# A change to a kernel

A Trainium2 kernel in raw Bass. Each change is traced through the code before it is run; then its result is given, and at the end why.

## The inputs

From the reference program:

~~~python
kernel_name = 'mk_seq_preln_d1_jaxref_r8_f4f777'
_drawn_inputs = setup_inputs
def setup_inputs(seed: int=0):
    np.random.seed(seed)
    _w = jnp.asarray
    def _L0_attn_setup():
        import jax, jax.numpy as jnp
        import numpy as np
        import math
        D = 128
        H = 16
        HEAD_D = D // H
        T = 256
        B = 4
        key = jax.random.key(seed)
        k1, k2, k3 = jax.random.split(key, 3)
        x = jax.random.normal(k1, (B, T, D), dtype=jnp.float32)
        w_attn = jax.random.normal(k2, (D, D + 2 * HEAD_D), dtype=jnp.float32) * (1.0 / math.sqrt(D))
        w_proj = jax.random.normal(k3, (D, D), dtype=jnp.float32) * (1.0 / math.sqrt(D))
        return {'x': x, 'w_attn': w_attn, 'w_proj': w_proj}
    _L0_attn_in = _L0_attn_setup()
    def _L0_ffn_setup():
        import jax, jax.numpy as jnp
        import numpy as np
        DIM = 128
        HEADS = 8
        NUM_EXPERTS = 8192
        NUM_KEYS = 32
        DIM_KEY = 64
        TOPK = 16
        def _rmsnorm(v, g):
            scale = jnp.sqrt(jnp.asarray(v.shape[-1], v.dtype))
            n = jnp.maximum(jnp.linalg.norm(v, axis=-1, keepdims=True), 1e-12)
            return v / n * g * scale
        key = jax.random.key(seed)
        ks = jax.random.split(key, 6)
        B, N = (2, 64)
        x = jax.random.normal(ks[0], (B, N, DIM), dtype=jnp.float32)
        gamma = jnp.ones((DIM,), dtype=jnp.float32)
        wq = jax.random.normal(ks[1], (2 * HEADS * DIM_KEY, DIM), dtype=jnp.float32) * 0.02
        keys = jax.random.normal(ks[2], (HEADS, NUM_KEYS, 2, DIM_KEY), dtype=jnp.float32) * 0.02
        table_down = jax.random.normal(ks[3], (NUM_EXPERTS, DIM), dtype=jnp.float32) * 0.02
        table_up = jax.random.normal(ks[4], (NUM_EXPERTS, DIM), dtype=jnp.float32) * 0.02
        return {'x': x, 'gamma': gamma, 'wq': wq, 'keys': keys, 'table_down': table_down, 'table_up': table_up}
    _L0_ffn_in = _L0_ffn_setup()
    _d = {'L0_attn_x': _L0_attn_in['x'], 'L0_attn_w_attn': _L0_attn_in['w_attn'], 'L0_attn_w_proj': _L0_attn_in['w_proj'], 'L0_ffn_gamma': _L0_ffn_in['gamma'], 'L0_ffn_wq': _L0_ffn_in['wq'], 'L0_ffn_keys': _L0_ffn_in['keys'], 'L0_ffn_table_down': _L0_ffn_in['table_down'], 'L0_ffn_table_up': _L0_ffn_in['table_up']}
    _x0 = _d['L0_attn_x']
    _d['L0_attn_x'] = jax.random.normal(jax.random.fold_in(jax.random.key(seed), 1), (16, 256, 128), dtype=_x0.dtype)
    del _x0
    return _d
def setup_inputs(seed=0):
    import zlib
    import numpy as np
    out = dict(_drawn_inputs(seed))
    spreads = {'L0_ffn_gamma': (1.0, 0.6)}
    factors = {'L0_ffn_wq': 8.0, 'L0_ffn_keys': 8.0, 'L0_ffn_table_down': 8.0, 'L0_ffn_table_up': 8.0}
    for name, (base, spread) in spreads.items():
        noise = np.random.default_rng([zlib.crc32(name.encode()), seed]).standard_normal(out[name].shape)
        drawn = base * np.exp(spread * noise) if base else spread * noise
        out[name] = jnp.asarray(drawn.astype(out[name].dtype))
    for name, factor in factors.items():
        out[name] = (out[name] * factor).astype(out[name].dtype)
    return out
~~~

## The kernel

This version passes the check below. Parts that the changes do not touch are left out, as marked.

~~~python
import concourse.bass as bass
from concourse import mybir
from contextlib import ExitStack
FP32 = mybir.dt.float32
BF16 = mybir.dt.bfloat16
FP16 = mybir.dt.float16
ALU = mybir.AluOpType
ACT = mybir.ActivationFunctionType
AX = mybir.AxisListType
P = 128
BATCHES, T, D = 16, 256, 128
TILES = T // P
H, HD = 16, 8
FH, KEYS, DK = 8, 32, 64
EXPERTS = KEYS * KEYS
CH = EXPERTS // P
TOPK = 16
LISTS = 2 * FH
LN_EPS = 1e-5
MASKED = -float(2 ** 100)
LOWEST = -3.0e38
SIM_PEAK = float(2 ** 15)
# ... lines 23 to 25 left out
RANKED = 8
NEAR_BLOCKS = ((0, 2, 1, 7), (2, 2, 1, 4))
# ... lines 28 to 30 left out
RANK_X, RANK_Y = 23, 31
BANK = 512
MAX_STEPS = 12
# ... lines 34 to 36 left out
def held(eng, value):
    return value if isinstance(value, int) else eng.to_reg(value)
def build(nc, x, w_attn, w_proj, gamma, wq, keys, down, up, consts, out):
    ctx = ExitStack()
    with ctx:
        def sb(name, shape, dt=FP32):
            return ctx.enter_context(nc.sbuf_tensor(name, shape, dt))
        raised = {}
        def signal(name, per_batch=1):
            sem = ctx.enter_context(nc.semaphore(name))
            raised[sem] = per_batch
            return sem
        def at(sem, batch, n):
            return batch * raised[sem] + n
        def every(sem, batch):
            return at(sem, batch, raised[sem])
# ... lines 53 to 113 left out
        ranked = sb("ranked", [P, TILES, FH, RANK_Y + RANKED + 1])
        best = ranked[:, :, :, 0:TOPK]
# ... lines 116 to 118 left out
        size = sb("size", [P, TILES, FH])
        cut = sb("cut", [P, TILES, FH])
        shifted = sb("shifted", [P, TILES, FH, TOPK])
        exps = sb("exps", [P, TILES, FH, TOPK])
# ... lines 123 to 136 left out
        misc = [ctx.enter_context(nc.psum_tensor(f"misc{n}", [P, BANK], FP32)) for n in range(2)]
# ... lines 138 to 165 left out
        max_scores = signal("max_scores", MAX_STEPS)
        max_kept = signal("max_kept", MAX_STEPS)
# ... lines 168 to 171 left out
        att_scores = signal("att_scores", MAX_STEPS)
        att_probs = signal("att_probs", MAX_STEPS)
# ... lines 174 to 181 left out
        ln2_step = signal("ln2_step", 6)
        scale2_made = signal("scale2_made")
        xn_made = signal("xn_made", 2)
        xn_tp = signal("xn_tp")
        xn_t_made = signal("xn_t_made")
        sim_made = signal("sim_made", 2)
        sim_kept = signal("sim_kept", 2)
        unit_step = signal("unit_step", 6)
        norms_made = signal("norms_made")
        sim_high = signal("sim_high", 2)
        sim_low = signal("sim_low", 2)
        piece_tp = signal("piece_tp", 2)
        piece_t_made = signal("piece_t_made", 2)
        hidden = signal("hidden", 2)
# ... lines 196 to 204 stand in the diff
        total_made = signal("total_made", 2)
        log_made = signal("log_made", 2)
        lse_step = signal("lse_step", 2)
        scores_made = signal("scores_made", TILES * FH)
        prob_made = signal("prob_made", TILES * FH)
        prob_masked = signal("prob_masked", TILES * FH)
        acc_added = signal("acc_added", TILES * (FH - 1))
        late_added = signal("late_added", FH - 1)
        x2_copied = signal("x2_copied", 16)
        x2_moved = signal("x2_moved", 16)
        xn_kept_in = signal("xn_kept_in", 16)
        acc_tp = signal("acc_tp", 2)
        gated = signal("gated", 2)
        down_made = signal("down_made", 2)
# ... lines 219 to 231 left out
        def _(eng):
            x_v = x.rearrange("b (j p) d -> b p j d", p=P)
            out_v = out.rearrange("b (j p) d -> b p j d", p=P)
            def load_x(b):
                value = held(eng, at(xhat_made, b, 0))
                if later(b):
                    eng.wait_ge(setup_dve, 1)
                    eng.wait_ge(xhat_made, value)
                eng.dma_start(xin[:, :, :], x_v[b]).then_inc(x_in, 16)
            def load_residual(b):
                value = held(eng, at(x2_made, b, 0))
                if later(b):
                    eng.wait_ge(setup_dve, 1)
                    eng.wait_ge(x2_made, value)
                eng.dma_start(xres[:, :, :], x_v[b]).then_inc(xres_in, 16)
            def store_pieces(b):
                value = held(eng, every(qk_high, b))
                read = held(eng, at(stack_in, b, 0))
                eng.wait_ge(qk_high, value)
                eng.wait_ge(qk_middle, value)
                eng.wait_ge(qk_low, value)
# ... lines 253 to 256 left out
            def look_ahead(b):
                used = held(eng, at(max_scores, b, 0))
                stored = held(eng, every(scratch_in, b))
# ... lines 260 to 270 left out
            def stack_pieces(b):
                used = held(eng, at(att_scores, b, 0))
                stored = held(eng, every(scratch_in, b))
# ... lines 274 to 282 left out
            def place_max_row(b):
                value = held(eng, every(max_t_made, b))
                used = held(eng, at(att_scores, b, 0))
                eng.wait_ge(max_t_made, value)
# ... lines 287 to 290 left out
            def age_x2(b):
                copied = held(eng, every(x2_copied, b))
                read = held(eng, at(fin_made, b, 0))
# ... lines 294 to 297 left out
            def copy_x2(b):
                made = held(eng, every(x2_made, b))
                moved = held(eng, at(x2_moved, b, 0))
                eng.wait_ge(x2_made, made)
                if later(b):
                    eng.wait_ge(x2_moved, moved)
                eng.dma_start(x2_kept[:, :, :], x2[:, :, :]).then_inc(x2_copied, 16)
            def keep_xn(b):
                made = held(eng, every(xn_t_made, b))
                used = held(eng, at(hidden, b, 0))
# ... lines 308 to 311 left out
            def store(b):
                value = held(eng, every(fin_made, b))
                eng.wait_ge(setup_dve, 1)
                eng.wait_ge(fin_made, value)
# ... lines 316 to 327 left out
                eng.wait_ge(stack_cleared, 4)
                eng.dma_start(k_stack[STACK:STACK + 1, :], ones_row).then_inc(ones_in, 16)
                store_pieces(0)
                look_ahead(0)
                stack_pieces(0)
                load_residual(0)
                load_x(2)
                store_pieces(1)
                look_ahead(1)
                place_max_row(0)
                stack_pieces(1)
                store_pieces(2)
                look_ahead(2)
                place_max_row(1)
# ... lines 342 to 353 stand in the diff
                    stack_pieces(i + 2)
                    place_max_row(i + 2)
                if p:
                    store_pieces(i + 3)
                    look_ahead(i + 3)
                if d:
                    store(i - 1)
            schedule(eng, prologue, iteration)
            eng.wait_ge(out_stored, every(out_stored, BATCHES - 1))
        @block.gpsimd
        def _(eng):
            def make_xhat(b):
                eng.wait_ge(ln1_step, every(ln1_step, b))
                if later(b):
# ... lines 368 to 371 left out
                eng.tensor_tensor(xhat[:, :, :], xin[:, :, :], mv1[:, :, 0:1].broadcast_to([P, TILES, D]),
# ... lines 373 to 375 left out
                eng.tensor_tensor(xhat[:, :, :], xhat[:, :, :], rstd1[:, :].unsqueeze(2).broadcast_to([P, TILES, D]),
                                  ALU.mult).then_inc(xhat_made, 1)
# ... lines 378 to 385 left out
            def make_xn(b):
                eng.wait_ge(ln2_step, every(ln2_step, b))
                if later(b):
                    eng.wait_ge(xn_made, at(xn_made, b, 0))
                if later(b):
                    eng.wait_ge(xn_tp, at(xn_tp, b, 0))
                eng.tensor_tensor(scale2[:, :], bounded[:, :], half_neg[:, :], ALU.pow).then_inc(scale2_made, 1)
                value = held(eng, every(scale2_made, b))
                eng.wait_ge(setup_pool, 1)
                eng.wait_ge(scale2_made, value)
                for j in range(TILES):
                    eng.tensor_scalar(xn[:, j, :], x2[:, j, :], mv2[:, j, 0:1], scale2[:, j:j + 1],
                                      ALU.subtract, ALU.mult).then_inc(xn_made, 1)
# ... lines 399 to 405 left out
            def add_head(b, j, h):
# ... lines 407 to 414 left out
                eng.tensor_tensor(acc[:, j, :], so_far, prob[:, j * FH + h, :], ALU.add).then_inc(acc_added, 1)
            def prologue():
                eng.memset(half_neg[:, :], -0.5).then_inc(setup_pool, 1)
                eng.memset(v_blocks[:, :, :], 0.0).then_inc(setup_pool, 1)
                eng.memset(one_blocks[:, :], 0.0).then_inc(setup_pool, 1)
                eng.memset(all_ones[:, :], 1.0).then_inc(setup_pool, 1)
                eng.wait_ge(setup_pool, 4)
                eng.memset(one_blocks[:, :].rearrange("p (m w) -> p m w", m=4)[:, :, 0:HD],
                           1.0).then_inc(setup_pool, 1)
                make_xhat(0)
                make_xhat(1)
                qk_low_piece(0)
                qk_low_piece(1)
                make_xhat(2)
                eng.wait_ge(unit_step, 3)
                eng.tensor_tensor(unit_inv[:, :], unit[:, :], half_neg[:, 0:1], ALU.pow).then_inc(unit_step, 1)
                make_xn(0)
                sim_low_piece(0, 0)
# ... lines 433 to 442 stand in the diff
                if a:
                    sim_low_piece(i + 1, 0)
                    sim_low_piece(i + 1, 1)
                if f:
                    add_head(i, 0, 3)
                if p:
                    qk_low_piece(i + 3)
                if f:
                    for h in range(4, FH):
                        add_head(i, 0, h)
                if f and a:
                    for h in range(1, FH):
                        add_head(i, 1, h)
            schedule(eng, prologue, iteration)
        @block.scalar
        def _(eng):
            def xhat_back(b):
# ... lines 460 to 462 left out
                eng.activation(xhat_t[:, :], misc[0][:, 0:T], ACT.Copy).then_inc(xhat_t_made, 1)
            def qk_high_piece(b):
# ... lines 465 to 469 left out
                eng.activation(qk_piece[:, 0, :], misc[1][:, :], ACT.Copy).then_inc(qk_high, 1)
# ... lines 471 to 473 left out
            def v_back(b):
# ... lines 475 to 477 left out
                eng.activation(v_next[:, :, :], misc[0][:, 0:TILES * HD].rearrange("p (j e) -> p j e", e=HD),
                               ACT.Copy).then_inc(v_next_made, 1)
            def copy_v(b):
# ... lines 481 to 485 left out
                eng.activation(v_blocks[:, :, :].rearrange("p j (m w) -> p j m w", m=4)[:, :, :, 0:HD],
                               v_next[:, :, :].unsqueeze(2).broadcast_to([P, TILES, 4, HD]),
# ... lines 488 to 499 left out
            def max_back(b):
# ... lines 501 to 503 left out
                eng.activation(max_t[:, :], misc[0][0:H * TILES, 0:P], ACT.Copy).then_inc(max_t_made, 1)
            def att_exp(b, u):
# ... lines 506 to 512 left out
                eng.activation(dst, att[u % 2][:, :], ACT.Exp, scale=float(HD) ** -0.5).then_inc(att_probs, 1)
            def invert_sums(b):
# ... lines 515 to 517 left out
                eng.activation(y_t[:, :], misc[0][:, T:2 * T], ACT.Ln).then_inc(y_log, 1)
                eng.wait_ge(y_log, every(y_log, b))
                eng.activation(y_t[:, :], y_t[:, :], ACT.Exp, scale=-1.0).then_inc(y_inverse, 1)
            def xn_back(b):
# ... lines 522 to 525 left out
                eng.activation(xn_t[:, :], misc[0][:, 0:T], ACT.Copy).then_inc(xn_t_made, 1)
            def sim_back(b, j):
                eng.wait_ge(sim_made, at(sim_made, b, j + 1))
                if later(b):
                    eng.wait_ge(key_step, at(key_step, b, 0))
                    eng.wait_ge(sim_low, at(sim_low, b, 0))
                eng.activation(sim[:, j, :], misc[1 - j][:, :], ACT.Copy).then_inc(sim_kept, 1)
# ... lines 533 to 538 left out
            def pieces_back(b, j):
                eng.wait_ge(piece_tp, at(piece_tp, b, j + 1))
                if later(b):
                    eng.wait_ge(scores_made, at(scores_made, b, 0))
                eng.activation(pieces_t[:, j, :, :].rearrange("p h t -> p (h t)"),
                               misc[0][:, :].bitcast(FP16), ACT.Copy).then_inc(piece_t_made, 1)
# ... lines 545 to 552 left out
            def best_exp(b, j):
# ... lines 554 to 556 left out
                eng.activation(exps[:, j, :, :].rearrange("p h k -> p (h k)"),
                               shifted[:, j, :, :].rearrange("p h k -> p (h k)"), ACT.Exp,
# ... lines 559 to 562 left out
            def pair_probs(b, j, h):
                g = j * FH + h
                if h == 0:
                    eng.wait_ge(lse_step, at(lse_step, b, j + 1))
                eng.wait_ge(scores_made, at(scores_made, b, g + 1))
                if later(b):
                    eng.wait_ge(acc_added, at(acc_added, b - 1, j * (FH - 1) + max(h, 1)))
                elif g == 0:
                    eng.wait_ge(setup_dve, 3)
                    eng.wait_ge(norms_made, 1)
                eng.activation(prob[:, g, :], score[g % BUFS][:, :], ACT.Exp, bias=neg_lse[:, j, h:h + 1],
                               scale=unit[:, :]).then_inc(prob_made, 1)
            def prologue():
# ... lines 576 to 582 left out
                for u in range(MAX_STEPS):
# ... lines 584 to 588 left out
                for u in range(MAX_STEPS):
# ... lines 590 to 592 left out
                for u in range(MAX_STEPS):
                    max_scores_back(1, u)
                xn_back(0)
                sim_back(0, 0)
                sim_back(0, 1)
# ... lines 598 to 604 left out
            def iteration(i, d, f, a, m, p):
                if a:
                    for u in range(MAX_STEPS):
# ... lines 608 to 612 left out
                    invert_sums(i + 1)
                if m:
                    copy_v(i + 2)
                    max_scores_back(i + 2, 0)
                    max_scores_back(i + 2, 1)
                if f:
                    best_exp(i, 0)
                if m:
                    for u in range(2, 5):
                        max_scores_back(i + 2, u)
                if f:
                    pieces_back(i, 0)
                if m:
                    for u in range(5, 9):
# ... lines 627 to 633 stand in the diff
                if a:
                    xn_back(i + 1)
                if f and not a:
# ... lines 637 to 652 stand in the diff
                if a:
                    sim_high_piece(i + 1, 1)
                if p:
                    xhat_back(i + 3)
                if f:
                    pair_probs(i, 0, 4)
                if p:
                    qk_high_piece(i + 3)
                    v_back(i + 3)
                if f:
                    pair_probs(i, 0, 5)
                    pair_probs(i, 0, 6)
                if p:
                    qk_middle_piece(i + 3)
                if f:
                    pair_probs(i, 0, 7)
                if m:
                    max_back(i + 2)
                if f:
                    for h in range(FH):
                        pair_probs(i, 1, h)
            schedule(eng, prologue, iteration)
        @block.vector
        def _(eng):
            def ln1(b):
# ... lines 678 to 680 left out
                value = held(eng, at(ln1_step, b, TILES))
                if later(b):
                    eng.wait_ge(setup_dve, 1)
                eng.wait_ge(ln1_step, value)
# ... lines 685 to 689 left out
                eng.tensor_scalar(ln_tmp[:, :], mv1[:, :, 1], LN_EPS, None, ALU.add).then_inc(ln1_step, 1)
            def qk_remainder(b):
# ... lines 692 to 695 left out
                eng.tensor_tensor(qk_rest[:, :], misc[1][:, :], qk_piece[:, 0, :],
                                  ALU.subtract).then_inc(qk_rest_made, 1)
            def fold_max(b, first, last):
                if first == 0:
                    eng.wait_ge(max_kept, every(max_kept, b))
                    eng.tensor_tensor(halves[0][:, :, 1, :], late_scores[:, :, 0:P], late_scores[:, :, P:T],
                                      ALU.max).then_inc(max_step, 1)
                for n in range(max(first, 1), min(last, 5)):
                    eng.wait_ge(max_step, at(max_step, b, n))
                    wide = halves[n - 1][:, :, :, :].rearrange("p h j k -> p (h j) k")
                    half = wide.shape[2] // 2
                    eng.tensor_tensor(halves[n][:, :, :, :].rearrange("p h j k -> p (h j) k"), wide[:, :, 0:half],
                                      wide[:, :, half:2 * half], ALU.max).then_inc(max_step, 1)
                if last < 6:
                    return
                eng.wait_ge(max_step, at(max_step, b, 5))
                if later(b):
                    eng.wait_ge(max_tp, at(max_tp, b, 0))
                eng.tensor_reduce(neg_max[:, :, :], halves[4][:, :, :, :], AX.X, ALU.max,
                                  negate=True).then_inc(max_step, 1)
            def make_y(b):
                eng.wait_ge(av_made, every(av_made, b))
                eng.wait_ge(y_inverse, every(y_inverse, b))
                eng.tensor_tensor(y_t[:, :], misc[0][:, 0:T], y_t[:, :], ALU.mult).then_inc(y_t_made, 1)
            def make_x2(b):
                eng.wait_ge(proj_made, every(proj_made, b))
                eng.wait_ge(xres_in, every(xres_in, b))
                if later(b):
                    eng.wait_ge(x2_copied, at(x2_copied, b, 0))
                if later(b):
                    eng.wait_ge(xn_made, at(xn_made, b, 0))
                eng.tensor_tensor(x2[:, :, :].rearrange("p j d -> p (j d)"),
                                  xres[:, :, :].rearrange("p j d -> p (j d)"),
                                  misc[1][:, 0:TILES * D], ALU.add).then_inc(x2_made, 1)
                eng.wait_ge(x2_made, every(x2_made, b))
                if later(b):
                    eng.wait_ge(scale2_made, at(scale2_made, b, 0))
                for j in range(TILES):
                    eng.bn_stats(stat2[:, j, :], x2[:, j, :]).then_inc(ln2_step, 1)
                value = held(eng, at(ln2_step, b, TILES))
                eng.wait_ge(setup_dve, 1)
                eng.wait_ge(ln2_step, value)
                for j in range(TILES):
                    eng.bn_aggr(mv2[:, j, :], stat2[:, j, :]).then_inc(ln2_step, 1)
                eng.wait_ge(ln2_step, at(ln2_step, b, 2 * TILES))
                eng.tensor_scalar(bounded[:, :], mv2[:, :, 1], LN_EPS, 1e-24 / D, ALU.add,
                                  ALU.mult).then_inc(ln2_step, 1)
                eng.wait_ge(ln2_step, at(ln2_step, b, 2 * TILES + 1))
                eng.tensor_tensor(bounded[:, :], mv2[:, :, 1], bounded[:, :], ALU.max).then_inc(ln2_step, 1)
            def select_keys(b, j):
# ... lines 746 to 748 left out
                value = held(eng, at(sim_kept, b, j + 1))
                eng.wait_ge(setup_dve, 1)
                eng.wait_ge(sim_kept, value)
                for h in range(FH):
                    eng.max(ranked[:, j, h, RANK_Y:RANK_Y + RANKED], ys_of[h]).then_inc(key_step, 1)
                for h in range(FH):
                    eng.max(ranked[:, j, h, RANK_X:RANK_X + RANKED], xs_of[h]).then_inc(key_step, 1)
                value = held(eng, at(key_step, b, n + FH))
                eng.wait_ge(setup_dve, 1)
                eng.wait_ge(key_step, value)
                for h in range(FH):
                    eng.match_replace(left[:, j, h, :], ranked[:, j, h, RANK_Y:RANK_Y + RANKED], ys_of[h],
                                      LOWEST).then_inc(key_step, 1)
            def sum_pairs(b, j):
# ... lines 763 to 773 stand in the diff
                                  ALU.add).then_inc(pair_step, 1)
                def block(whole, col, a0, na, b0, nb):
                    dst = whole[:, :, col:col + na * nb].rearrange("p h (a b) -> p h a b", b=nb)
                    xs = tops_x[:, :, a0:a0 + na].unsqueeze(3).broadcast_to([P, FH, na, nb])
                    ys = tops_y[:, :, b0:b0 + nb].unsqueeze(2).broadcast_to([P, FH, na, nb])
                    eng.tensor_tensor(dst, xs, ys, ALU.add).then_inc(pair_step, 1)
                    return col + na * nb
                col = KEYS
                for shape in NEAR_BLOCKS:
                    col = block(near, col, *shape)
                col = block(cand, col, *FAR_BLOCK)
                eng.tensor_tensor(cand[:, :, col:PAIRS], left[:, j, :, :], first_x.broadcast_to([P, FH, KEYS]),
                                  ALU.add).then_inc(pair_step, 1)
            def select_pairs(b, j):
                n = j * PAIR_STEPS
                value = held(eng, at(pair_step, b, n + len(NEAR_BLOCKS) + 1))
                eng.wait_ge(setup_dve, 1)
                eng.wait_ge(pair_step, value)
                n += SUM_STEPS
                for h in range(FH):
                    eng.max(best[:, j, h, 0:8], near[:, h, :]).then_inc(pair_step, 1)
                for half in range(2):
                    value = held(eng, at(pair_step, b, n + (half + 1) * FH // 2))
                    eng.wait_ge(setup_dve, 1)
                    eng.wait_ge(pair_step, value)
                    for h in range(half * FH // 2, (half + 1) * FH // 2):
                        eng.match_replace(cand[:, h, 0:NEAR], best[:, j, h, 0:8], near[:, h, :],
                                          LOWEST).then_inc(pair_step, 1)
                n += FH
                for half in range(2):
                    value = held(eng, at(pair_step, b, n + (half + 1) * FH // 2))
                    eng.wait_ge(setup_dve, 1)
                    eng.wait_ge(pair_step, value)
                    for h in range(half * FH // 2, (half + 1) * FH // 2):
# ... lines 808 to 824 stand in the diff
            def log_sum_exp(b, j):
                if later(b):
                    eng.wait_ge(prob_made, at(prob_made, b, 0))
                eng.wait_ge(log_made, at(log_made, b, j + 1))
                eng.scalar_tensor_tensor(neg_lse[:, j, :], best[:, j, :, 0], neg_unit[:, :],
# ... lines 830 to 837 stand in the diff
            def add_late_head(h):
                g = FH + h
                eng.wait_ge(prob_masked, at(prob_masked, BATCHES - 1, g + 1))
                if h == 1:
                    eng.wait_ge(acc_tp, at(acc_tp, BATCHES - 1, 0))
                else:
                    eng.wait_ge(late_added, h - 1)
                so_far = prob[:, FH, :] if h == 1 else acc[:, 1, :]
                eng.tensor_tensor(acc[:, 1, :], so_far, prob[:, g, :], ALU.add).then_inc(late_added, 1)
            def gate(b, j):
                eng.wait_ge(act_made, every(act_made, b))
                if later(b):
                    eng.wait_ge(down_made, at(down_made, b, 0))
                eng.wait_ge(acc_tp, at(acc_tp, b, j + 1))
                toks = slice(j * P, (j + 1) * P)
                eng.tensor_tensor(gated_t[:, :, toks], score[j][:, :].rearrange("p (c t) -> p c t", t=P),
                                  act_t[:, :, toks], ALU.mult).then_inc(gated, 1)
            def finish(b):
# ... lines 856 to 864 left out
                eng.tensor_tensor(fin[:, :, :].rearrange("p j d -> p (j d)"),
                                  residual[:, :, :].rearrange("p j d -> p (j d)"),
                                  misc[1][:, 0:TILES * D], ALU.add).then_inc(fin_made, 1)
            def prologue():
# ... lines 869 to 880 left out
                fold_max(0, 0, 6)
                ln1(2)
                eng.wait_ge(wkey_made, 1)
                eng.tensor_scalar(wkey[:, :], score[0][:, BANK:2 * BANK], gam[:, 0:1], None,
                                  ALU.mult).then_inc(wkey_read, 1)
                eng.wait_ge(wkey_read, 1)
                eng.tensor_tensor(wkey_sq[:, :], wkey[:, :], wkey[:, :], ALU.mult).then_inc(unit_step, 1)
                eng.wait_ge(weights_in, 6 * 16)
                eng.tensor_scalar(wdt[:, :], wdt[:, :], gam[:, 0:1], None, ALU.mult).then_inc(setup_done, 1)
                eng.wait_ge(norms_made, 1)
                eng.tensor_reduce(unit[:, :], score[0][:, 0:BANK], AX.X, ALU.max).then_inc(unit_step, 1)
                eng.wait_ge(unit_step, 2)
                eng.tensor_scalar(unit[:, :], unit[:, :], 1e-30, D / SIM_PEAK ** 2, ALU.max,
                                  ALU.mult).then_inc(unit_step, 1)
                eng.wait_ge(unit_step, 4)
                eng.tensor_scalar(wkey[:, :], wkey[:, :], unit_inv[:, :], None, ALU.mult).then_inc(setup_done, 1)
                eng.reciprocal(unit[:, :], unit_inv[:, :]).then_inc(unit_step, 1)
                eng.wait_ge(unit_step, 5)
                eng.tensor_scalar(neg_unit[:, :], unit[:, :], -1.0, None, ALU.mult).then_inc(unit_step, 1)
                make_y(0)
                make_x2(0)
                fold_max(1, 0, 6)
                qk_remainder(2)
            def iteration(i, d, f, a, m, p):
# ... lines 905 to 923 stand in the diff
                if d:
                    gate(i - 1, 1)
# ... lines 926 to 934 stand in the diff
                    mask(i, 0, 2)
                    mask(i, 0, 3)
                    mask(i, 0, 4)
                    mask(i, 0, 5)
                if p:
                    qk_remainder(i + 3)
                if f:
                    mask(i, 0, 6)
                    mask(i, 0, 7)
                    mask(i, 1, 0)
                    if not a:
                        mask(i, 1, 1)
                        add_late_head(1)
                    for h in range(1 if a else 2, FH):
# ... lines 949 to 957 left out
        def _(eng):
# ... lines 959 to 968 left out
            def xhat_transpose(b, reader, of_batch):
                eng.wait_ge(xhat_made, every(xhat_made, b))
                eng.wait_ge(reader, every(reader, of_batch))
                two_transposes(misc[0], xhat, xhat_tp)
            def project_qkv(b, reader, of_batch):
                eng.wait_ge(xhat_t_made, every(xhat_t_made, b))
                eng.wait_ge(reader, every(reader, of_batch))
                eng.matmul(misc[1][:, 0:T], wa[:, 0:D], xhat_t[:, :], start=True, stop=True)
                eng.matmul(misc[1][:, T:2 * T], wa[:, 2 * HD:D + 2 * HD], xhat_t[:, :],
                           start=True, stop=True).then_inc(qk_made, 1)
                for j in range(TILES):
                    ins = eng.matmul(misc[0][:, j * HD:(j + 1) * HD], xhat_t[:, j * P:(j + 1) * P],
# ... lines 981 to 997 left out
            def max_transpose(b, reader, of_batch):
                eng.wait_ge(max_step, every(max_step, b))
                eng.wait_ge(reader, every(reader, of_batch))
                eng.transpose(misc[0][0:H * TILES, 0:P], neg_max[:, :, :].rearrange("p h j -> p (h j)"),
# ... lines 1002 to 1022 left out
            def weigh_values(b, j, reader, of_batch):
# ... lines 1024 to 1029 left out
                for m in range(4):
                    for n in range(2):
                        for g in range(4):
                            block = (one_blocks[:, :] if n else v_blocks[:, j, :])[:, 32 * m:32 * m + 32]
                            rows = misc[0][32 * g:32 * g + 32, n * T:(n + 1) * T]
# ... lines 1035 to 1041 left out
            def project_y(b, reader, of_batch):
                eng.wait_ge(y_t_made, every(y_t_made, b))
                eng.wait_ge(reader, every(reader, of_batch))
                for j in range(TILES):
                    ins = eng.matmul(misc[1][:, j * D:(j + 1) * D], y_t[:, j * P:(j + 1) * P], wp[:, :],
                                     start=True, stop=True)
                ins.then_inc(proj_made, 1)
            def xn_transpose(b, reader, of_batch):
                eng.wait_ge(xn_made, every(xn_made, b))
                eng.wait_ge(reader, every(reader, of_batch))
                two_transposes(misc[0], xn, xn_tp)
            def key_scores(b, j, reader, of_batch):
                eng.wait_ge(reader, every(reader, of_batch))
                eng.wait_ge(xn_t_made, every(xn_t_made, b))
                eng.matmul(misc[1 - j][:, :], xn_t[:, j * P:(j + 1) * P], wkey[:, :],
# ... lines 1057 to 1069 left out
            def piece_transposes(b, j, reader, value):
                eng.wait_ge(sim_kept, every(sim_kept, b))
                eng.wait_ge(reader, value)
                eng.wait_ge(sim_low, at(sim_low, b, j + 1))
                dst = misc[0][:, :].bitcast(FP16)
# ... lines 1075 to 1078 left out
            def pair_scores(b, j, h, a, m):
                g = j * FH + h
                if h == 0:
                    eng.wait_ge(piece_t_made, at(piece_t_made, b, j + 1))
                if g < 2 and not a:
                    eng.wait_ge(act_made, at(act_made, b, g + 1))
                elif g < 2:
                    if later(b):
                        eng.wait_ge(gated, at(gated, b - 1, g + 1))
                elif g == 2 and m:
                    eng.wait_ge(max_kept, every(max_kept, b + 2))
                elif g == 2 and a:
                    eng.wait_ge(att_probs, every(att_probs, b + 1))
                elif g == 2:
                    eng.wait_ge(prob_masked, at(prob_masked, b - 1, TILES * FH - 1))
                else:
                    eng.wait_ge(prob_masked, at(prob_masked, b, g - 2))
                for half in range(2):
                    cols = slice(half * BANK, (half + 1) * BANK)
                    ins = eng.matmul(score[g % BUFS][:, cols], pieces_t[:, j, h, :], sel[:, cols],
                                     start=True, stop=True)
                ins.then_inc(scores_made, 1)
            def acc_transposes(b, j):
                eng.wait_ge(prob_masked, every(prob_masked, b))
                eng.wait_ge(act_made, at(act_made, b, j + 1))
                if j == 1 and isinstance(b, int) and b == BATCHES - 1:
                    eng.wait_ge(late_added, FH - 1)
                else:
                    eng.wait_ge(acc_added, at(acc_added, b, (FH - 1) * (j + 1)))
                for c in range(CH):
                    ins = eng.transpose(score[j][:, c * P:(c + 1) * P], acc[:, j, c * P:(c + 1) * P], ident[:, :])
                ins.then_inc(acc_tp, 1)
            def expert_output(b, j, chunks, reader, of_batch):
# ... lines 1112 to 1114 left out
                for c in chunks:
                    ins = eng.matmul(misc[1][:, j * D:(j + 1) * D], gated_t[:, c, j * P:(j + 1) * P],
# ... lines 1117 to 1122 left out
            def prologue():
# ... lines 1124 to 1130 left out
                for u in range(MAX_STEPS):
# ... lines 1132 to 1139 left out
                for u in range(MAX_STEPS):
# ... lines 1141 to 1148 left out
                for u in range(4, MAX_STEPS):
# ... lines 1150 to 1156 left out
            def iteration(i, d, f, a, m, p):
                if a:
                    eng.wait_ge(max_t_made, every(max_t_made, i + 1))
                if a and d:
                    hidden_units(i - 1, 1, range(0, 4), xn_kept)
                for u in range(MAX_STEPS):
                    if a:
                        scores_for_probs(i + 1, u)
                    if d and f:
                        if u < 4 and a:
                            hidden_units(i - 1, 1, range(4 + u, 5 + u), xn_kept)
                        elif u >= 4 and a:
                            hidden_units(i - 1, 0, range(u - 4, u - 3), xn_kept)
                if d and f and not a:
                    hidden_units(i - 1, 1, range(CH), xn_kept)
                    hidden_units(i - 1, 0, range(CH), xn_kept)
# ... lines 1173 to 1222 stand in the diff
                if f:
                    pair_scores(i, 0, 5, a, m)
                    pair_scores(i, 0, 6, a, m)
                if p:
                    eng.wait_ge(v_next_made, every(v_next_made, i + 3))
                    keep_busy(misc[0], 2)
                if f:
                    pair_scores(i, 0, 7, a, m)
                if p:
                    keep_busy(misc[0], 2)
                if m:
                    if p:
                        max_transpose(i + 2, v_next_made, i + 3)
                    else:
# ... lines 1237 to 1246 left out
                for n in range(4):
                    if f:
                        pair_scores(i, 1, n, a, m)
# ... lines 1250 to 1253 left out
                if f:
                    for h in range(4, FH):
                        pair_scores(i, 1, h, a, m)
                        if m:
                            keep_busy(misc[0], 4)
# ... lines 1259 to 1293 left out
~~~

## The check

Each version is built for the chip and then run in the instruction-level simulator with its race detector on. The run must end, and the outputs must be finite and agree with the reference within bounds. A version can fail by a data race, a semaphore race, a deadlock, NaN or inf, wrong values, a read of memory that it has not written, or a refusal by the build. The simulator fills memory that was never written with NaN and refuses most reads of bytes that still belong to an earlier tile.

## Change 1, to the kernel above

~~~diff
--- before.py
+++ after.py
@@ -196,9 +196,12 @@
         act_made = signal("act_made", 2)
         KEY_STEPS = LISTS + FH
         SUM_STEPS = len(NEAR_BLOCKS) + 3
-        PAIR_STEPS = SUM_STEPS + 3 * FH + 2
+        PAIR_STEPS = SUM_STEPS + 3 * FH
+        size_made = signal("size_made")
+        cut_made = signal("cut_made")
         key_step = signal("key_step", TILES * KEY_STEPS)
-        top_placed = signal("top_placed")
+        top_placed = signal("top_placed", 2)
+        first_placed = signal("first_placed")
         pair_step = signal("pair_step", TILES * PAIR_STEPS)
         shifted_made = signal("shifted_made", 2)
         exps_made = signal("exps_made", 2)
@@ -342,12 +345,12 @@
             def iteration(i, d, f, a, m, p):
                 if d and f:
                     age_x2(i - 1)
-                if f:
-                    copy_x2(i)
                 if a:
                     load_residual(i + 1)
                 if p:
                     load_x(i + 3)
+                if f:
+                    copy_x2(i)
                 if a:
                     keep_xn(i)
                 if m:
@@ -433,10 +436,10 @@
                 sim_low_piece(0, 1)
                 qk_low_piece(2)
             def iteration(i, d, f, a, m, p):
+                if a:
+                    make_xn(i + 1)
                 if p:
                     make_xhat(i + 3)
-                if a:
-                    make_xn(i + 1)
                 if f:
                     add_head(i, 0, 1)
                     add_head(i, 0, 2)
@@ -627,7 +630,6 @@
                         max_scores_back(i + 2, u)
                 if f:
                     log_sum(i, 0)
-                    pieces_back(i, 1)
                 if m:
                     for u in range(9, MAX_STEPS):
                         max_scores_back(i + 2, u)
@@ -637,16 +639,17 @@
                     activate(i, 0)
                     activate(i, 1)
                 if f:
+                    pieces_back(i, 1)
                     best_exp(i, 1)
                     pair_probs(i, 0, 0)
+                    pair_probs(i, 0, 1)
                     log_sum(i, 1)
-                    pair_probs(i, 0, 1)
                 if a:
                     sim_back(i + 1, 0)
+                    sim_back(i + 1, 1)
                 if f:
                     pair_probs(i, 0, 2)
                 if a:
-                    sim_back(i + 1, 1)
                     sim_high_piece(i + 1, 0)
                 if f:
                     pair_probs(i, 0, 3)
@@ -763,11 +766,10 @@
                 eng.wait_ge(key_step, at(key_step, b, (j + 1) * KEY_STEPS))
                 tops = ranked[:, j, :, RANK_X:RANK_Y + RANKED]
                 tops_x = tops[:, :, 0:RANKED]
-                if j == 0:
-                    placed = misc[1][:, 0:FH * 2 * RANKED].rearrange("p (h k) -> p h k", k=2 * RANKED)
-                    eng.tensor_copy(placed, tops).then_inc(top_placed, 1)
-                    eng.wait_ge(top_placed, every(top_placed, b))
-                    tops = placed
+                placed = misc[1][:, 0:FH * 2 * RANKED].rearrange("p (h k) -> p h k", k=2 * RANKED)
+                eng.tensor_copy(placed, tops).then_inc(top_placed, 1)
+                eng.wait_ge(top_placed, at(top_placed, b, j + 1))
+                tops = placed
                 first_x, tops_y = tops[:, :, 0:1], tops[:, :, RANKED:2 * RANKED]
                 xs = sim[:, j, :].rearrange("p (h a k) -> p h a k", a=2, k=KEYS)[:, :, 0, :]
                 eng.tensor_tensor(near[:, :, 0:KEYS], xs, tops_y[:, :, 0:1].broadcast_to([P, FH, KEYS]),
@@ -808,17 +810,22 @@
                         eng.max(best[:, j, h, 8:16], cand[:, h, :]).then_inc(pair_step, 1)
                 n += 2 * FH
                 eng.wait_ge(pair_step, at(pair_step, b, n))
-                ends = ranked[:, j, :, TOPK - 1:RANK_Y + RANKED:RANKED]
-                eng.tensor_reduce(size[:, j, :], ends, AX.X, ALU.add,
-                                  apply_absolute_value=True).then_inc(pair_step, 1)
-                eng.tensor_tensor(shifted[:, j, :, :], best[:, j, :, :],
-                                  best[:, j, :, 0:1].broadcast_to([P, FH, TOPK]),
+                first = best[:, j, :, 0:1]
+                if j == 0:
+                    first = misc[1][:, FH * 2 * RANKED:FH * (2 * RANKED + 1)].unsqueeze(2)
+                    eng.tensor_copy(first, best[:, j, :, 0:1]).then_inc(first_placed, 1)
+                    eng.wait_ge(first_placed, every(first_placed, b))
+                eng.tensor_tensor(shifted[:, j, :, :], best[:, j, :, :], first.broadcast_to([P, FH, TOPK]),
                                   ALU.subtract).then_inc(shifted_made, 1)
-                value = held(eng, at(pair_step, b, n + 1))
+            def place_cut(b):
+                ends = ranked[:, :, :, TOPK - 1:RANK_Y + RANKED:RANKED]
+                eng.tensor_reduce(size[:, :, :], ends, AX.X, ALU.add,
+                                  apply_absolute_value=True).then_inc(size_made, 1)
+                value = held(eng, every(size_made, b))
                 eng.wait_ge(setup_dve, 1)
-                eng.wait_ge(pair_step, value)
-                eng.scalar_tensor_tensor(cut[:, j, :], size[:, j, :], -1.5 * float(2 ** -21), best[:, j, :, TOPK - 1],
-                                         ALU.mult, ALU.add).then_inc(pair_step, 1)
+                eng.wait_ge(size_made, value)
+                eng.scalar_tensor_tensor(cut[:, :, :], size[:, :, :], -1.5 * float(2 ** -21), best[:, :, :, TOPK - 1],
+                                         ALU.mult, ALU.add).then_inc(cut_made, 1)
             def sum_best(b, j):
                 eng.wait_ge(exps_made, at(exps_made, b, j + 1))
                 eng.tensor_reduce(total[:, j, :], exps[:, j, :, :], AX.X, ALU.add).then_inc(total_made, 1)
@@ -830,8 +837,8 @@
                                          log_total[:, j, :], ALU.mult, ALU.subtract).then_inc(lse_step, 1)
             def mask(b, j, h):
                 g = j * FH + h
-                if h == 0:
-                    eng.wait_ge(pair_step, at(pair_step, b, (j + 1) * PAIR_STEPS))
+                if g == 0:
+                    eng.wait_ge(cut_made, every(cut_made, b))
                 eng.wait_ge(prob_made, at(prob_made, b, g + 1))
                 eng.scalar_tensor_tensor(prob[:, g, :], score[g % BUFS][:, :], cut[:, j, h:h + 1], prob[:, g, :],
                                          ALU.is_ge, ALU.mult).then_inc(prob_masked, 1)
@@ -905,19 +912,17 @@
                 if f:
                     select_keys(i, 0)
                     select_keys(i, 1)
+                    sum_pairs(i, 0)
+                    select_pairs(i, 0)
+                    sum_pairs(i, 1)
+                if a:
+                    make_y(i + 1)
+                if d:
+                    gate(i - 1, 0)
+                if a:
+                    make_x2(i + 1)
                 if p:
                     ln1(i + 3)
-                if f:
-                    sum_pairs(i, 0)
-                    select_pairs(i, 0)
-                if a:
-                    make_y(i + 1)
-                if f:
-                    sum_pairs(i, 1)
-                if a:
-                    make_x2(i + 1)
-                if d:
-                    gate(i - 1, 0)
                 if f:
                     sum_best(i, 0)
                     select_pairs(i, 1)
@@ -926,9 +931,13 @@
                 if f:
                     log_sum_exp(i, 0)
                 if m:
-                    fold_max(i + 2, 0, 6)
+                    fold_max(i + 2, 0, 3)
                 if f:
                     sum_best(i, 1)
+                if m:
+                    fold_max(i + 2, 3, 6)
+                if f:
+                    place_cut(i)
                     mask(i, 0, 0)
                     log_sum_exp(i, 1)
                     mask(i, 0, 1)
@@ -1173,50 +1182,49 @@
                 if a:
                     weigh_values(i + 1, 0, max_t_made, i + 1)
                     weigh_values(i + 1, 1, max_t_made, i + 1)
+                if d:
+                    acc_transposes(i - 1, 0)
                 if m:
                     scores_for_max(i + 2, 0)
                     scores_for_max(i + 2, 1)
                 if a:
                     if f:
-                        eng.wait_ge(pair_step, at(pair_step, i, SUM_STEPS))
+                        eng.wait_ge(pair_step, at(pair_step, i, PAIR_STEPS + SUM_STEPS))
                     project_y(i + 1, y_t_made, i + 1)
                 if f:
                     if a:
                         piece_transposes(i, 0, y_t_made, every(y_t_made, i + 1))
                     else:
                         piece_transposes(i, 0, sim_kept, every(sim_kept, i))
-                if d:
-                    acc_transposes(i - 1, 0)
                 if m:
                     for u in range(2, 7):
                         scores_for_max(i + 2, u)
                 if f:
                     piece_transposes(i, 1, piece_t_made, at(piece_t_made, i, 1))
                 if m:
-                    for u in range(7, 9):
+                    for u in range(7, 10):
                         scores_for_max(i + 2, u)
                 if d:
                     acc_transposes(i - 1, 1)
                 if m:
-                    for u in range(9, MAX_STEPS):
+                    for u in range(10, MAX_STEPS):
                         scores_for_max(i + 2, u)
                 if f and not a:
                     hidden_units(i, 0, range(CH), xn_t)
                     hidden_units(i, 1, range(CH), xn_t)
                 if f:
                     pair_scores(i, 0, 0, a, m)
-                    pair_scores(i, 0, 1, a, m)
                 if a:
                     xn_transpose(i + 1, piece_t_made, i)
-                if f:
-                    pair_scores(i, 0, 2, a, m)
-                if a:
                     key_scores(i + 1, 0, x2_made, i + 1)
                     key_scores(i + 1, 1, xn_t_made, i + 1)
+                if f:
+                    pair_scores(i, 0, 1, a, m)
+                    pair_scores(i, 0, 2, a, m)
+                    pair_scores(i, 0, 3, a, m)
                 if p:
                     xhat_transpose(i + 3, sim_kept, i + 1)
                 if f:
-                    pair_scores(i, 0, 3, a, m)
                     pair_scores(i, 0, 4, a, m)
                 if p:
                     project_qkv(i + 3, sim_kept, i + 1)
~~~

### Trace

1. The diff, hunk by hunk.
 - Signals: `PAIR_STEPS` loses 2. `size_made`, `cut_made` and `first_placed` are new. `top_placed` goes to 2 per batch.
 - Sync queue: `copy_x2(i)` moves behind the two loads.
 - Pool: `make_xn(i + 1)` moves ahead of `make_xhat(i + 3)`.
 - Scalar: `pieces_back(i, 1)` moves from after `log_sum(i, 0)` to after `xn_back(i + 1)`. `pair_probs(i, 0, 1)` and `sim_back(i + 1, 1)` move earlier.
 - `sum_pairs`: both j now copy `tops` into `misc[1]` columns 0 to 127.
 - `select_pairs`: for j == 0 the first value goes through `misc[1]` columns 128 to 135. The cut moves to `place_cut`, over both tiles.
 - `mask`: waits `cut_made` at g == 0.
 - Vector order: `sum_pairs(i, 1)`, `make_y`, `gate(i - 1, 0)`, `make_x2`, then `ln1`. `fold_max` is split at 3.
 - PE: `acc_transposes(i - 1, 0)` moves earlier, the `project_y` wait grows, and `xn_transpose` with both `key_scores` moves before `pair_scores(i, 0, 1)`.

2. Step counts. `SUM_STEPS` is 2 + 3 = 5: one first `near` sum, two near blocks, one far block and one `left` sum. `select_pairs` raises `pair_step` by 8 + 8 + 8 = 24. `PAIR_STEPS` = 5 + 24 = 29, and the two removed increments were the old size and cut. The counts agree.

3. Do the new operands fit? `FH * 2 * RANKED` is 8 * 16 = 128 columns and the first values take 8 more, against 512 in the bank, all fp32. `tops_x` is bound before `tops = placed`, so it stays in SBUF. Each sum therefore has one PSUM input, as does the `shifted` subtraction. The Trainium skill's PSUM page allows a VectorE instruction at most one tensor input from PSUM, so these are legal.

4. Is `placed` for j = 1 written over bytes still being read? `select_pairs(i, 0)` ends with a wait for `pair_step` at 5 + 24 = 29, which covers all five sums of j = 0. The `first` columns 128 to 135 are disjoint from 0 to 127. Before `project_y(i + 1)` writes `misc[1]`, PE waits for `at(pair_step, i, PAIR_STEPS + SUM_STEPS)` = 58i + 34, which is the last sum of j = 1. The subtraction reading `first` is earlier on the strict-FIFO Vector queue, and a Vector op does not start until the pipe has emptied. This closes.

5. Does `place_cut` read finished data? The slice 15:39:8 gives columns 15, 23 and 31, so the reduction turns [P, 2, 8, 3] into [P, 2, 8]. Column 15 comes from the second `max` of each tile, and each `select_pairs` has waited for those. `size_made` is waited before the cut, and `cut_made` before mask g = 0. Later masks follow that wait on the same engine. This closes.

6. PE against Vector: can `gate(i - 1, 0)` before `make_x2(i + 1)` stall? The gate needs `acc_tp`, and `acc_transposes(i - 1, 0)` now stands ahead of `project_y(i + 1)` on PE. `make_y` stands ahead of the gate. The transposes need masks and additions of batch i - 1, all issued in the previous iteration. The lines placing the `activate` calls among the attention steps are left out, so that part stays open.

7. Scalar against PE: what does the move of `pieces_back(i, 1)` meet? Take i = 0, with f and a set. The Scalar order after the change is `log_sum(0, 0)`, the remaining `max_scores_back(2, u)`, then `xn_back(1)`, then `pieces_back(0, 1)`. The old order had `pieces_back(0, 1)` right after `log_sum(0, 0)`, ahead of `xn_back(1)`.

8. What does `xn_back(1)` need? It reads `misc[0][:, 0:T]`, which `xn_transpose(1, ...)` fills by `two_transposes(misc[0], xn, xn_tp)`. Its wait lines are left out. The `xn_tp` signal is made by those transposes, and the read has meaning only after them.

9. When does that transpose issue? The PE line is `xn_transpose(i + 1, piece_t_made, i)`, and its body has `eng.wait_ge(reader, every(reader, of_batch))`. With `piece_t_made = signal("piece_t_made", 2)`, the value for batch 0 is 0 * 2 + 2 = 2.

10. Who raises `piece_t_made` to 2? The printed increment is in `pieces_back`, once per tile. `pieces_back(0, 0)` gives 1, earlier on Scalar. `pieces_back(0, 1)` gives 2 and now stands behind `xn_back(1)`. Its own need, `piece_tp` at 2, can be met: `piece_transposes(0, 1, ...)` waits only for `piece_t_made` at 1. So the data would be ready in `misc[0]`, but Scalar does not reach the instruction.

11. The cycle: Scalar is held at `xn_back(1)` for `xn_tp` of batch 1. PE is held at `xn_transpose(1)` for `piece_t_made` 2. That increment sits behind `xn_back(1)` in the Scalar stream. PE first meets `pair_scores(0, 0, 0)`, which needs `piece_t_made` at 1 and, with a set, no gate because `later(0)` is false, so it passes. Scalar executes its stream in order, so nothing can jump ahead. Could a skipped branch break the cycle? `xn_back` runs under `a`, `pieces_back` under `f`, and both hold in every iteration but the ends. The cycle is there from the first one.

12. Remaining moves, briefly. Pool's `make_xn` ahead of `make_xhat` depends on `ln2_step` from `make_x2`, which precedes `ln1` on Vector, so the two orders match. `load_residual(i + 1)` ahead of `copy_x2(i)` needs `x2_made` at `at(x2_made, i + 1, 0)`, the completion of batch i, already made. `sim_back(i + 1, 1)` earlier matches `key_scores` earlier on PE.

13. Weighing. The `misc[1]` reuse and the merged cut close. The exchange of `pieces_back(i, 1)` with `xn_back(i + 1)` against the unchanged `xn_transpose(i + 1, piece_t_made, i)` makes a wait cycle on every schedule, met in the first iteration. The only unseen line is the wait in `xn_back`; the expected result is a hang.

Verdict before the run: it deadlocks (chance of passing: 3 in 100).

### Result

The version deadlocked.

~~~text
DeadlockException: Deadlock detected!
simulate(): machine quiescent with 13 timeline(s) still parked — deadlock:
  Core 0: ACT waits for PE, PE waits for ACT.
  The program has branches, so an instruction said to be still to come may never run.
  Core 0: ACT is stuck at I-991 (EventSemaphore, just before kernel.py:529): xn_tp (Sem147) is 1 and must be >= 2. PE I-3716 (Matmult, kernel.py:976) would add 1, but comes 1 instruction after I-3715, where PE is stuck; 3 more instructions would add to it.
  Core 0: PE is stuck at I-3715 (Matmult, kernel.py:976): piece_t_made (Sem156) is 1 and must be >= 2. ACT I-994 (Activation, kernel.py:546) would add 1, but comes 2 instructions after I-991, where ACT is stuck; 8 more instructions would add to it.
  Core 0: DVE is stuck at I-2025 (TensorReduce, kernel.py:831): exps_made (Sem166) is 1 and must be >= 2. ACT I-997 (Activation, kernel.py:560) wou
~~~

## Trying a fix

Steps 7 to 11 found this: ACT stops before `xn_back(1)`, wanting `xn_tp` 2. PE stops in `xn_transpose(1, piece_t_made, 0)`, wanting `piece_t_made` 2. ACT I-994, `pieces_back(0, 1)`, would raise that. DVE's `exps_made` wait follows from it; its line is cut short.

~~~diff
--- before.py
+++ after.py
@@ -634,4 +634,6 @@
                     for u in range(9, MAX_STEPS):
                         max_scores_back(i + 2, u)
+                if f:
+                    pieces_back(i, 1)
                 if a:
                     xn_back(i + 1)
@@ -640,5 +642,4 @@
                     activate(i, 1)
                 if f:
-                    pieces_back(i, 1)
                     best_exp(i, 1)
                     pair_probs(i, 0, 0)
~~~

`piece_transposes(i, 1)` needs only `piece_t_made` 1, so `pieces_back(i, 1)` can finish before `xn_back(i + 1)`, and `xn_transpose` then finds its 2. The copy still stands later than before the change, behind the remaining `max_scores_back` calls. No count changes. The earlier `acc_transposes(i - 1, 0)` waits for `act_made` 1 only, and the order of the `activate` calls is left out, so a hidden race remains possible. Passing is likely. Chance of passing: 80 in 100.

The patched version passed the check.

The run confirms that the old exchange was the fault; the patched version was not run on a chip. The patch cures it and gives up only that exchange with `xn_back(i + 1)` and, where `a` is not set, the one with the `activate` calls. The place after `log_sum(i, 0)` also stands ahead of `xn_back(i + 1)`; it was not run with the rest of the change. "needs only `piece_t_made` 1" is false: `piece_transposes` also waits for `sim_kept` and `sim_low`. `acc_transposes` does not wait for `act_made` only: it also waits for `prob_masked` and `acc_added`. The feared `act_made` race was a guess at left-out lines; no race was reported.

## Why change 1 failed

The rule comes from the code and the message: an engine's stream stops at an unmet wait, so two streams hang when each waits on an increment that stands behind the other's wait. Before the change, the evacuation of the second tile's pieces stood ahead of `xn_back(i + 1)`, which protected the transpose's wait. A chip would likely hang as well (not run): the Trainium skill's page on debugging hangs lists an unsatisfiable set of semaphore waits as a cause.

The trace in hindsight. The forecast before the first run was right, and for the real cause; steps 9 to 11 decided it. Step 10 is false in "waits only for `piece_t_made` at 1": `piece_transposes` also waits for `sim_kept` at 2 and `sim_low` at 2 for batch 0, tile 1. Both are supplied in the prologues, so the cycle stands. Step 4 is false in "a Vector op does not start until the pipe has emptied": the VectorE page says that an op that is not held starts earlier. In step 3 the PSUM input of the `shifted` subtraction exists for tile 0 alone; for tile 1 `first` stays in SBUF, which is legal too. Step 8 rested on the left-out wait of `xn_back`; the message confirms it as `xn_tp`. Step 13 is false in "The only unseen line": the body of `two_transposes` is left out too. The doubt of step 6 about `activate` is not settled by the deadlock, but the patched version keeps those calls' order and ran to its end.

To carry over. When an instruction that raises a semaphore moves later on one engine's queue, list every wait that needs its increment, and check that none of those waits stands before an increment that a wait now ahead of the moved instruction needs, directly or through other engines.
